# A change to a kernel

A Trainium2 kernel in raw Bass. Each change is traced through the code before it is run; then its result is given, and at the end why.

## The inputs

From the reference program:

~~~python
kernel_name = 'mk_seq_preln_d1_jaxref_r8_f91847'
_drawn_inputs = setup_inputs
def setup_inputs(seed: int=0):
    np.random.seed(seed)
    _w = jnp.asarray
    def _L0_attn_setup():
        import jax, jax.numpy as jnp
        import numpy as np
        H = 8
        LN_EPS = 1e-05
        key = jax.random.key(seed)
        ks = jax.random.split(key, 4)
        B, S, D = (4, 256, 128)
        x = jax.random.normal(ks[0], (B, S, D), dtype=jnp.float32)
        sc = 1.0 / np.sqrt(D)
        Wq = jax.random.normal(ks[1], (D, D), dtype=jnp.float32) * sc
        Wk = jax.random.normal(ks[2], (D, D), dtype=jnp.float32) * sc
        Wv = jax.random.normal(ks[3], (D, D * H), dtype=jnp.float32) * sc
        return {'x': x, 'Wq': Wq, 'bq': jnp.zeros((D,), jnp.float32), 'Wk': Wk, 'bk': jnp.zeros((D,), jnp.float32), 'Wv': Wv, 'bv': jnp.zeros((D * H,), jnp.float32), 'gamma': jnp.ones((D,), jnp.float32), 'beta': jnp.zeros((D,), jnp.float32)}
    _L0_attn_in = _L0_attn_setup()
    def _L0_ffn_setup():
        import jax, jax.numpy as jnp
        import numpy as np
        E = 8
        TOP_K = 2
        D = 128
        DFF = 4 * D
        key = jax.random.key(seed)
        ks = jax.random.split(key, 6)
        b, s = (4, 128)
        x = jax.random.normal(ks[0], (b, s, D), dtype=jnp.float32)
        centroids = jax.random.normal(ks[1], (E, D), dtype=jnp.float32)
        W1 = jax.random.normal(ks[2], (E, D, DFF), dtype=jnp.float32) * (1.0 / np.sqrt(D))
        b1 = jax.random.normal(ks[3], (E, DFF), dtype=jnp.float32) * 0.01
        W2 = jax.random.normal(ks[4], (E, DFF, D), dtype=jnp.float32) * (1.0 / np.sqrt(DFF))
        b2 = jax.random.normal(ks[5], (E, D), dtype=jnp.float32) * 0.01
        return {'x': x, 'centroids': centroids, 'W1': W1, 'b1': b1, 'W2': W2, 'b2': b2}
    _L0_ffn_in = _L0_ffn_setup()
    _d = {'L0_attn_x': _L0_attn_in['x'], 'L0_attn_Wq': _L0_attn_in['Wq'], 'L0_attn_bq': _L0_attn_in['bq'], 'L0_attn_Wk': _L0_attn_in['Wk'], 'L0_attn_bk': _L0_attn_in['bk'], 'L0_attn_Wv': _L0_attn_in['Wv'], 'L0_attn_bv': _L0_attn_in['bv'], 'L0_attn_gamma': _L0_attn_in['gamma'], 'L0_attn_beta': _L0_attn_in['beta'], 'L0_ffn_centroids': _L0_ffn_in['centroids'], 'L0_ffn_W1': _L0_ffn_in['W1'], 'L0_ffn_b1': _L0_ffn_in['b1'], 'L0_ffn_W2': _L0_ffn_in['W2'], 'L0_ffn_b2': _L0_ffn_in['b2']}
    _x0 = _d['L0_attn_x']
    _d['L0_attn_x'] = jax.random.normal(jax.random.fold_in(jax.random.key(seed), 1), (32, 256, 128), dtype=_x0.dtype)
    del _x0
    return _d
def setup_inputs(seed=0):
    import zlib
    import numpy as np
    out = dict(_drawn_inputs(seed))
    spreads = {'L0_attn_bq': (0.0, 0.1),
     'L0_attn_bk': (0.0, 0.8),
     'L0_attn_bv': (0.0, 0.1),
     'L0_attn_gamma': (1.0, 0.2),
     'L0_attn_beta': (0.0, 0.1)}
    factors = {'L0_ffn_b1': 8.0, 'L0_ffn_b2': 8.0}
    for name, (base, spread) in spreads.items():
        noise = np.random.default_rng([zlib.crc32(name.encode()), seed]).standard_normal(out[name].shape)
        drawn = base * np.exp(spread * noise) if base else spread * noise
        out[name] = jnp.asarray(drawn.astype(out[name].dtype))
    for name, factor in factors.items():
        out[name] = (out[name] * factor).astype(out[name].dtype)
    return out
~~~

## The kernel

This version passes the check below. Parts that the changes do not touch are left out, as marked.

~~~python
from contextlib import ExitStack
import concourse.bass as bass
from concourse import mybir
ALU = mybir.AluOpType
ACT = mybir.ActivationFunctionType
AX = mybir.AxisListType
F32 = mybir.dt.float32
F32R = mybir.dt.float32r
BF16 = mybir.dt.bfloat16
I32 = mybir.dt.int32
U32 = mybir.dt.uint32
P = 128
B, S, D = 32, 256, 128
H = 8
DK = D // H
EPS = 1e-5
TILES = B * S // P
RING = 4
M_ROW = 96
E = 8
DFF = 4 * D
FC = DFF // P
TOP_K = 2
SLOTS = 512
ROWS = B * S
REGION = ROWS + SLOTS
FFN_TILES = (ROWS * TOP_K + E * (SLOTS - 1)) // SLOTS
WIDTH = D + 2
def build(nc, x_in, Wq, bq, Wk, bk, Wv, bv, gamma, beta, cent, W1, b1, W2, b2, out):
    with ExitStack() as ctx:
        def sb(name, shape, dt=F32):
            return ctx.enter_context(nc.sbuf_tensor(name, shape, dt))
        def sem(name):
            return ctx.enter_context(nc.semaphore(name))
        X1 = sb("X1", [P, TILES, D])
        q_stack = [sb(f"q_stack{n}", [P, H, S], F32R) for n in range(RING)]
        k_stack = [sb(f"k_stack{n}", [P, H, S], F32R) for n in range(RING)]
        probs = [sb(f"probs{n}", [P, H, 2, S]) for n in range(2)]
        v_aug = [sb(f"v_aug{n}", [P, 4, H, 32]) for n in range(2)]
# ... lines 40 to 45 left out
        xnT = [sb(f"xnT{n}", [P, 512]) for n in range(2)]
        z = sb("z", [P, 4, D])
        row_max = [sb(f"row_max{n}", [P, 2, H]) for n in range(2)]
        neg_maxT = [sb(f"neg_maxT{n}", [H, S], F32R) for n in range(2)]
# ... lines 50 to 60 left out
        ident = sb("ident", [P, P])
        Wq_raw = sb("Wq_raw", [P, D])
        Wk_raw = sb("Wk_raw", [P, D])
        Wq_p = sb("Wq_p", [P, D])
        Wk_p = sb("Wk_p", [P, D])
        Wv_raw = sb("Wv_raw", [P, D * H])
        Wv_s = sb("Wv_s", [P, D])
        bv_raw = sb("bv_raw", [P, D * H])
        bv_s = sb("bv_s", [P, D])
# ... lines 70 to 79 left out
        y_row = [[sb(f"y_row{n}_{k}", [P, 4, WIDTH]) for k in range(TOP_K)] for n in range(2)]
        yT = sb("yT", [P, 512])
        cent_raw = sb("cent_raw", [E, D])
        centT = sb("centT", [P, E])
        expn = sb("expn", [P, 4, E])
# ... lines 85 to 93 left out
        before = sb("before", [P, P], BF16)
# ... lines 95 to 113 left out
        passed = sb("passed", [P, FFN_TILES, E])
        passed_end = sb("passed_end", [P, FFN_TILES, E])
        tile_e = sb("tile_e", [P, FFN_TILES])
        tile_start = sb("tile_start", [P, FFN_TILES])
        tile_k = sb("tile_k", [P, FFN_TILES])
        tile_row = sb("tile_row", [P, FFN_TILES])
        table = sb("table", [P, FFN_TILES, 2], I32)
        pad_start = sb("pad_start", [P, E], I32)
        pad_rows = sb("pad_rows", [P, SLOTS // P, WIDTH])
        slots = nc.dram_tensor("slots", (E * REGION + SLOTS, WIDTH), F32).ap()
        b_all = sb("b_all", [P, E, FC + 1])
        b_cur = [sb(f"b_cur{n}", [P, FC + 1]) for n in range(4)]
# ... lines 126 to 136 stand in the diff
        q_rest_ready, k_rest_ready = sem("q_rest_ready"), sem("k_rest_ready")
        v_rest_ready = sem("v_rest_ready")
        x_loaded = [sem(f"x_loaded{n}") for n in range(2)]
        bn_ready = sem("bn_ready")
        mv_ready = sem("mv_ready")
        var_ready = sem("var_ready")
        rstd_ready = sem("rstd_ready")
        shift_ready, shift2_ready = sem("shift_ready"), sem("shift2_ready")
        z_ready = sem("z_ready")
        zT_ready = sem("zT_ready")
        xnT_ready = sem("xnT_ready")
        q_proj, k_proj, v_proj = sem("q_proj"), sem("k_proj"), sem("v_proj")
        q_hi_ready, q_lo_ready = sem("q_hi_ready"), sem("q_lo_ready")
        k_hi_ready, k_lo_ready = sem("k_hi_ready"), sem("k_lo_ready")
        v_ready = sem("v_ready")
        stack_placed = [sem(f"stack_placed{n}") for n in range(RING)]
        m_placed = [sem(f"m_placed{n}") for n in range(RING)]
        smax_ready = sem("smax_ready")
        smax_reduced = sem("smax_reduced")
        maxT_ready = sem("maxT_ready")
        neg_maxT_ready = sem("neg_maxT_ready")
        st_ready = sem("st_ready")
        exp_done = sem("exp_done")
# ... lines 160 to 181 left out
        centT_psum, centT_ready = sem("centT_psum"), sem("centT_ready")
# ... lines 183 to 188 left out
        yT_psum, yT_ready = sem("yT_psum"), sem("yT_ready")
        logits_ready, expn_ready = sem("logits_ready"), sem("expn_ready")
        gating = sem("gating")
        picked_ready = sem("picked_ready")
        rank_ready = sem("rank_ready")
        filled, slots_known = sem("filled"), sem("slots_known")
        scattered = [[sem(f"scattered{n}_{k}") for k in range(TOP_K)] for n in range(2)]
        GATING = 13
        def wait(eng, s, value):
            if not isinstance(value, int) or value > 0:
                eng.wait_ge(s, value)
        class Period:
            def __init__(self, i, r):
                self.i, self.r, self.fixed = i, r, isinstance(i, int)
                self.odd = r % 2 == 1
            def batch(self, lag):
                o = self.r - lag
                b = self.i * 4 + o
                if self.fixed and not 0 <= b < B:
                    return None
                return b, self.i + o // 4, o % 4
            def pair(self, lead):
                o = self.r + lead
                assert o % 2 == 0
                n = self.i * 2 + o // 2
# ... lines 214 to 219 stand in the diff
            for j in range(-4, 12):
                body(Period(j // 4, j % 4))
            with eng.Fori(3, 7) as i:
                for r in range(4):
                    body(Period(i, r))
            for j in range(28, 40):
                body(Period(j // 4, j % 4))
        def cols(t, first, count):
            pattern = "p h t s -> p (h t s)" if len(t.shape) == 4 else "p h s -> p (h s)"
            return t[:].rearrange(pattern)[:, first * 512:(first + count) * 512]
        w1_raw = [cols(probs[0], n, 1) for n in range(2)]
        w2_raw = [cols(probs[0], 2 + n, 1) for n in range(2)]
        h_f32 = [cols(probs[1], n, 1) for n in range(2)]
        oT = [cols(probs[1], 2 + n, 1) for n in range(2)]
        res = [cols(probs[1], 4 + n, 1) for n in range(2)]
        rows = SLOTS // P * WIDTH
        y_tile = [probs[b][:].rearrange("p h t s -> p (h t s)")[:, c:c + rows].rearrange("p (c w) -> p c w", w=WIDTH)
                  for b, c in ((0, 4 * 512), (0, 4 * 512 + rows), (0, 4 * 512 + 2 * rows), (1, 6 * 512))]
        w1_hi = [cols(q_stack[0], n, 1) for n in range(2)]
        w2_hi = [cols(q_stack[0], 2 + n, 1) for n in range(2)]
        w1_lo = [cols(q_stack[1], n, 1) for n in range(2)]
        w2_lo = [cols(q_stack[1], 2 + n, 1) for n in range(2)]
        y_hi = [cols(q_stack[2], n, 1) for n in range(2)]
# ... lines 243 to 252 stand in the diff
            def tile(self, lead):
                o = self.r + lead
                n = self.i * 4 + o
                if self.fixed and not 0 <= n < FFN_TILES:
                    return None
                return n, self.i + o // 4, o % 4
        def steps(eng, body):
            last = (FFN_TILES - 3) // 4
            for t in range(-2, 4):
                body(Step(t // 4, t % 4))
            with eng.Fori(1, last) as i:
                for r in range(4):
# ... lines 265 to 278 left out
        block = ctx.enter_context(nc.Block())
        @block.sync
        def _(sp):
# ... lines 282 to 286 left out
            sp.dma_start(cent_raw[:], cent).then_inc(cent_loaded, 16)
# ... lines 288 to 290 left out
            sp.dma_start(bq_c[:], bq.rearrange("(h d o) -> d h o", h=H, o=1), allow_slow_non_contiguous=True).then_inc(qk_loaded, 16)
            sp.dma_start(Wk_raw[:], Wk).then_inc(qk_loaded, 16)
            sp.dma_start(bk_c[:], bk.rearrange("(h d o) -> d h o", h=H, o=1), allow_slow_non_contiguous=True).then_inc(qk_loaded, 16)
            load_x(1, 1)
            sp.dma_start(Wv_raw[:], Wv).then_inc(v_loaded, 16)
            sp.dma_start(bv_raw[:], bv.rearrange("(o n) -> o n", o=1).broadcast_to([P, D * H])).then_inc(v_loaded, 16)
            def body(t):
                if not t.odd:
                    p = t.pair(4)
                    if p and not (t.fixed and p[0] < 2):
                        wait(sp, bn_ready, 4 * (p[0] - 1))
                        load_x(*p)
                nb = t.batch(-1)
                if nb:
                    b, bi, slot = nb
                    n = bi * 2 + slot // 2
                    par = (slot // 2) % 2
                    wait(sp, q_lo_ready, n + 1)
                    wait(sp, k_lo_ready, n + 1)
                    if t.fixed and b < RING:
# ... lines 311 to 313 left out
                    half = slice((slot % 2) * S, (slot % 2) * S + S)
                    for part, (qs, ks) in enumerate(((q_hi, k_hi), (q_lo, k_hi), (q_hi, k_lo))):
                        for stack, src in ((q_stack, qs), (k_stack, ks)):
                            sp.dma_start(
                                stack[slot][part * DK:(part + 1) * DK, :, :].rearrange("p h s -> p (h s)").bitcast(F32),
                                src[par][:, half].bitcast(F32)).then_inc(stack_placed[slot], 16)
                nb = t.batch(4)
# ... lines 321 to 365 left out
        def _(pool):
            pool.memset(minus_half[:], -0.5).then_inc(const_ready, 1)
            pool.memset(ident[:], 0.0).then_inc(const_ready, 1)
            pool.wait_ge(const_ready, 2)
            pool.affine_select(out=ident[:], in_=ident[:], compare_op=ALU.not_equal, fill=1.0, base=0,
                               pattern=[[-1, P]], channel_multiplier=1).then_inc(const_ready, 1)
            def set_stack(n):
                pool.memset(k_stack[n][:].bitcast(F32), 1.0).then_inc(k_rest_ready, 1)
            def set_v_and_route():
# ... lines 375 to 388 left out
                pool.memset(pad_rows[:, :, D + 1].bitcast(I32), 2 * ROWS).then_inc(route_const, 1)
# ... lines 390 to 392 left out
            def body(t):
                ln1 = None if t.odd else t.pair(4)
                ln2 = t.pair(-5) if t.odd else None
# ... lines 396 to 401 left out
                if not t.odd and t.pair(2):
                    n, par = t.pair(2)
                    lo_part(n, par, k_f32, k_hi, k_lo, k_hi_ready, k_lo_ready)
                nb = t.batch(3)
                if nb:
                    b, bi, slot = nb
                    par = slot % 2
# ... lines 409 to 416 left out
                if t.odd and t.pair(3):
                    n, par = t.pair(3)
# ... lines 419 to 425 left out
                k, pr = (1, t.pair(-9)) if t.odd else (0, t.pair(-8))
                if pr and not t.odd:
# ... lines 428 to 430 left out
                if pr:
                    n, par_s = pr
                    for c in range(4):
                        pool.indirect_dma_start(slots, bass.IndirectOffsetOnAxis(slot_idx[par_s][:, k, c:c + 1], 0),
                                                y_row[par_s][k][:, c, :], None).then_inc(scattered[par_s][k], 16)
                if t.fixed and t.i == -1:
# ... lines 437 to 464 left out
                        pool.wait_ge(added[o % 2], 64 * ((i + o // 4) * 2 + (o % 4) // 2 + 1))
                    pool.wait_ge(gate_row_ready, n + 1)
                    pool.wait_ge(ticked, B // 2 + n)
                    pool.tensor_tensor(tick[1][:], tick[0][:], tick[0][:], ALU.add).then_inc(ticked, 1)
                    for c in range(SLOTS // P):
                        pool.indirect_dma_start(
                            out_rows, bass.IndirectOffsetOnAxis(gate_row[r][:, c, 1:2].bitcast(I32), 0),
                            res[par][:, c * P:(c + 1) * P], None, bounds_check=last_row, oob_is_err=False,
                            compute_op=ALU.add).then_inc(added[par], 16)
            steps(pool, expert)
            pool.wait_ge(added[0], 64 * ((FFN_TILES + 1) // 2))
            pool.wait_ge(added[1], 64 * (FFN_TILES // 2))
# ... lines 477 to 483 stand in the diff
            act.activation(Wk_p[:].rearrange("p (d h) -> p d h", h=H),
                           Wk_raw[:].rearrange("p (h d) -> p d h", h=H), ACT.Copy).then_inc(qk_ready, 1)
            act.wait_ge(norm_loaded, 2 * 16)
            def exps(t, h):
                nb = t.batch(2)
                if nb:
                    b, bi, slot = nb
# ... lines 491 to 497 stand in the diff
                prep_k = None if t.odd else t.pair(2)
                ry = None if t.odd else t.pair(-6)
                rl = t.pair(-7) if t.odd else None
                for h in range(H):
                    exps(t, h)
                    if h in (0, 1) and prep:
                        n = prep[0]
                        if h == 0:
                            wait(act, shift_ready, n + 1)
                            wait(act, zT_ready, n)
                        for c in range(2 * h, 2 * h + 2):
                            last = act.activation(z[:, c, :], tile_of(n, c), ACT.Identity, bias=shift[:, c:c + 1],
                                                  scale=rstd[:, c:c + 1])
                        if h == 1:
                            last.then_inc(z_ready, 1)
                    if h in (1, 2) and ry:
                        ny, py = ry
                        if h == 1:
                            wait(act, shift2_ready, ny + 1)
                            if not (t.fixed and ny < 2):
                                act.wait_ge(scattered[py][0], 64 * same_parity(t, -6))
                        for c in range(2 * h - 2, 2 * h):
                            last = act.activation(y_row[py][0][:, c, 0:D], tile_of(ny, c), ACT.Identity,
                                                  bias=shift2[:, c:c + 1], scale=rstd2[:, c:c + 1])
                        if h == 2:
                            last.then_inc(y_ready, 1)
# ... lines 524 to 530 stand in the diff
                        wait(act, maxT_ready, b + 1)
# ... lines 532 to 538 stand in the diff
                        act.wait_ge(stack_placed[slot], 96 * (bi + 1))
                        act.dma_start(q_stack[slot][M_ROW:M_ROW + 1, :, :].rearrange("p h s -> p (h s)").bitcast(F32),
                                      neg_maxT[slot % 2][:].bitcast(F32)).then_inc(m_placed[slot], 16)
                    if h == 2 and prep_k:
                        n, par = prep_k
                        wait(act, k_proj, n + 1)
                        wait(act, k_lo_ready, n)
                        act.activation(k_f32[:], ps_proj[:], ACT.Identity, bias=bk_c[:, 0:1])
                        act.activation(k_hi[par][:], ps_proj[:], ACT.Identity, bias=bk_c[:, 0:1]).then_inc(k_hi_ready, 1)
                    if h == 3 and prep:
                        n, par = prep
                        wait(act, zT_ready, n + 1)
                        wait(act, v_proj, n - 1)
                        act.activation(xnT[par][:], ps_proj[:], ACT.Identity, bias=beta_c[:, 0:1],
                                       scale=gamma_c[:, 0:1]).then_inc(xnT_ready, 1)
                    if h == 5 and prep:
                        n, par = prep
                        wait(act, q_proj, n + 1)
                        if not (t.fixed and n < 2):
                            for o in (t.r + 3 - 4, t.r + 3 - 3):
                                act.wait_ge(stack_placed[o % 4], 96 * (t.i + o // 4 + 1))
                        wait(act, q_lo_ready, n)
                        act.activation(q_f32[:], ps_proj[:], ACT.Identity, bias=bq_c[:, 0:1])
                        act.activation(q_hi[par][:], ps_proj[:], ACT.Identity, bias=bq_c[:, 0:1]).then_inc(q_hi_ready, 1)
# ... lines 563 to 569 stand in the diff
                            act.wait_ge(scattered[py][1], 64 * same_parity(t, -6))
                        act.activation(y_row[py][1][:, :, 0:D], y_row[py][0][:, :, 0:D], ACT.Copy).then_inc(y_copied, 1)
            periods(act, body)
            act.wait_ge(table_ready, 1)
            pad(act, range(E // 2))
            act.activation(gelu_first[:], minus_half[:], ACT.Gelu)
            def hidden(t, f):
                if t.tile(0):
                    n, i, r = t.tile(0)
                    par = r % 2
                    if f == 0:
                        act.wait_ge(b_ready, n + 1)
                    act.wait_ge(h_psum, 4 * n + f + 1)
                    if not (t.fixed and 4 * n + f < 2):
                        act.wait_ge(h_lo_ready, 4 * n + f - 1)
                    act.activation(h_f32[f % 2], ps_h[f], ACT.Gelu, bias=b_cur[r][:, f:f + 1]).then_inc(h_f32_ready, 1)
                    if f == 0 and since(n, 2):
                        act.wait_ge(o_psum, n - 1)
                    act.activation(h_hi[par][f], ps_h[f], ACT.Gelu, bias=b_cur[r][:, f:f + 1]).then_inc(h_hi_ready, 1)
            def body_b(t):
                hidden(t, 0)
                if t.tile(1):
                    n, i, r = t.tile(1)
                    act.wait_ge(yT2_psum, n + 1)
                    act.activation(y_hi[r % 2], ps_y, ACT.Copy).then_inc(y_hi_ready, 1)
                hidden(t, 1)
                hidden(t, 2)
                hidden(t, 3)
            steps(act, body_b)
        @block.tensor
# ... lines 600 to 606 stand in the diff
                    b, bi, slot = nb
                    if k == 0:
                        pe.wait_ge(stack_placed[slot], 96 * (bi + 1))
                    sc, hp = k // 4, k % 4
                    wait(pe, smax_reduced, 8 * b + k - 1)
                    for hh in range(2):
                        h = 2 * hp + hh
                        last = pe.matmul(ps_max[k % 2][:, hh, :], q_stack[slot][0:M_ROW, h, sc * P:(sc + 1) * P],
                                         k_stack[slot][0:M_ROW, h, :], start=True, stop=True)
                    last.then_inc(smax_ready, 1)
            def st_unit(t, h):
                nb = t.batch(2)
                if nb:
# ... lines 620 to 628 stand in the diff
                nb = t.batch(lag)
                if nb:
                    b, bi, slot = nb
                    n = bi * 2 + slot // 2
                    if g == 0:
                        if t.fixed and b == 0:
                            pe.wait_ge(v_rest_ready, 2)
                        wait(pe, v_ready, n + 1)
                        wait(pe, att_ready, b)
                    wait(pe, exp_done, 8 * b + 4 * g + 4)
                    for tc in range(2):
                        for j in range(4):
                            h = 4 * g + j
                            last = pe.matmul(ps_av[32 * j:32 * j + 32, g, :],
                                             v_aug[(slot // 2) % 2][:, 2 * (slot % 2) + tc, h, :],
                                             probs[slot % 2][:, h, tc, :], start=(tc == 0), stop=(tc == 1),
                                             tile_position=(0, 32 * j))
                    last.then_inc(av_done, 1)
# ... lines 647 to 653 stand in the diff
                for k in range(8):
                    max_unit(t, k)
                    st_unit(t, k)
                    if k == 1 and t.batch(1):
# ... lines 658 to 667 stand in the diff
                        wait(pe, q_hi_ready, n + 1)
                        pe.matmul(ps_proj[:], Wk_p[:], xnT[par][:], start=True, stop=True).then_inc(k_proj, 1)
                    if k == 2 and rank_n:
# ... lines 671 to 677 stand in the diff
                                             picked[:, c:c + 1, :].to_broadcast([P, 4 - c, E]),
                                             start=False, stop=(c == 3))
                        last.then_inc(rank_ready, 1)
                    if k == 3 and prep:
# ... lines 682 to 687 stand in the diff
                    if k == 5 and prep:
                        n, par = prep
                        if t.fixed and n == 0:
                            pe.wait_ge(qk_ready, 2)
                        wait(pe, xnT_ready, n + 1)
                        pe.matmul(ps_proj[:], Wq_p[:], xnT[par][:], start=True, stop=True).then_inc(q_proj, 1)
# ... lines 694 to 720 stand in the diff
                        av(t, 3, 1)
                    if k == 7:
                        av(t, 2, 0)
            periods(pe, body)
            pe.wait_ge(table_ready, 1)
            def three(o, w_hi, w_lo, x_hi, x_lo, start, stop):
                pe.matmul(o, w_hi, x_hi, start=start, stop=False)
                pe.matmul(o, w_lo, x_hi, start=False, stop=False)
                return pe.matmul(o, w_hi, x_lo, start=False, stop=stop)
            def body_b(t):
                for f in range(FC):
                    part = slice(f * P, (f + 1) * P)
                    if t.tile(0):
# ... lines 734 to 741 left out
                        three(ps_h[f], w1_hi[par][:, part], w1_lo[par][:, part], y_hi[par], y_lo[par],
# ... lines 743 to 756 left out
                    if f == 1 and t.tile(-2):
# ... lines 758 to 761 left out
                        for c in range(SLOTS // P):
                            last = pe.transpose(ps_t[:, c * P:(c + 1) * P], oT[r % 2][:, c * P:(c + 1) * P], ident[:])
                        last.then_inc(o_tok_psum, 1)
                    if f == 0 and t.tile(1):
# ... lines 766 to 769 left out
                        for c in range(SLOTS // P):
                            last = pe.transpose(ps_y[:, c * P:(c + 1) * P], y_tile[r][:, c, 0:D], ident[:])
# ... lines 772 to 774 left out
        def _(dve):
            dve.memset(q_stack[0][:].bitcast(F32), 0.0).then_inc(q_rest_ready, 1)
            def set_up(r):
                for n in (1, 2) if r == 1 else (3,):
                    dve.memset(q_stack[n][:].bitcast(F32), 0.0).then_inc(q_rest_ready, 1)
                if r == 3:
                    dve.wait_ge(v_loaded, 2 * 16)
                    dve.tensor_reduce(Wv_s[:], Wv_raw[:].rearrange("p (n g) -> p n g", g=8), AX.X, ALU.add).then_inc(wv_ready, 1)
                    dve.tensor_reduce(bv_s[:], bv_raw[:].rearrange("p (n g) -> p n g", g=8), AX.X, ALU.add).then_inc(wv_ready, 1)
            def reduce_unit(t, k):
                nb = t.batch(0)
                if nb:
                    b, bi, slot = nb
                    if k == 0:
                        wait(dve, maxT_ready, b - 1)
                    sc, hp = k // 4, k % 4
                    wait(dve, smax_ready, 8 * b + k + 1)
                    dve.tensor_reduce(row_max[slot % 2][:, sc, 2 * hp:2 * hp + 2], ps_max[k % 2][:], AX.X,
                                      ALU.max).then_inc(smax_reduced, 1)
            def own(n, count):
                wait(dve, gating, GATING * n + count)
            def step(ins):
                ins.then_inc(gating, 1)
            def over_e(a):
                return a[:].unsqueeze(2).to_broadcast([P, 4, E])
            def choose(k, n, par):
                if k == 2:
                    wait(dve, expn_ready, n + 1)
                    step(dve.tensor_scalar(den[:], expn[:], 1.0, None, ALU.add))
# ... lines 804 to 809 left out
                    step(last)
                if k == 5:
                    for c in range(4):
                        last = dve.max_index(top_e[:, c, :], top[:, c, :], sig[:, c, :])
                    step(last)
                if k == 6:
                    own(n, 4)
                    step(dve.tensor_copy(top_f[:], top_e[:, :, 0:TOP_K]))
                if k == 7:
                    own(n, 5)
                    for c in range(TOP_K):
                        last = dve.tensor_tensor(chosen[c][:], expert_n[:].unsqueeze(1).to_broadcast([P, 4, E]),
# ... lines 822 to 828 stand in the diff
                    dve.tensor_tensor(picked[:, 0:4, :], chosen[0][:], chosen[1][:], ALU.add).then_inc(picked_ready, 1)
                    step(dve.tensor_tensor(gate_sum[:], top[:, :, 0], top[:, :, 1], ALU.add))
                if k == 2:
                    own(n, 7)
                    step(dve.reciprocal(gate_rcp[:], gate_sum[:]))
                if k == 3:
                    wait(dve, rank_ready, n + 1)
                    wait(dve, filled, n)
                    step(dve.tensor_tensor(slot_all[:], rank[:, 0:4, :], fill[:].unsqueeze(1).to_broadcast([P, 4, E]), ALU.add))
                    own(n, 9)
                    dve.tensor_tensor(fill[:], rank[:, 4, :], fill[:], ALU.add).then_inc(filled, 1)
                if k == 4:
                    wait(dve, y_copied, n + 1)
                    for c in range(TOP_K):
                        dve.tensor_tensor(y_row[par][c][:, :, D], top[:, :, c], gate_rcp[:], ALU.mult)
                        last = dve.tensor_copy(y_row[par][c][:, :, D + 1].bitcast(I32), token[:])
                    step(last)
                if k == 5:
                    own(n, 10)
                    step(dve.tensor_scalar(token[:], token[:], float(4 * P), None, ALU.add))
                    for c in range(TOP_K):
                        last = dve.tensor_tensor(slot_sel[c][:], slot_all[:], chosen[c][:], ALU.mult)
                    step(last)
                if k == 6:
                    own(n, 12)
                    for c in range(TOP_K):
                        last = dve.tensor_reduce(slot_f[:, c, :], slot_sel[c][:], AX.X, ALU.add)
                    step(last)
                if k == 7:
                    own(n, 13)
                    if not (t.fixed and n < 2):
                        for c in range(TOP_K):
                            dve.wait_ge(scattered[par][c], 64 * same_parity(t, -8))
                    dve.tensor_copy(slot_idx[par][:], slot_f[:]).then_inc(slots_known, 1)
# ... lines 863 to 869 stand in the diff
                    if k == 1 and ln1:
                        wait(dve, bn_ready, 4 * ln1[0] + 4)
                    if k == 5 and ln2:
                        wait(dve, bn2_ready, 4 * ln2[0] + 4)
                    if k == 4 and chn:
                        own(chn[0], 2)
                    if k == 5 and chn:
                        own(chn[0], 3)
                    reduce_unit(t, k)
                    if k == 2 and t.fixed and t.i == -1 and t.odd:
                        set_up(t.r)
                    if k == 2 and t.fixed and t.i == t.r == 0:
# ... lines 882 to 884 left out
                    if k == 5 and t.fixed and t.i == t.r == 0:
                        dve.wait_ge(floats_ready, 5)
                    if k == 4 and t.batch(3):
                        b, bi, slot = t.batch(3)
                        par = slot % 2
# ... lines 890 to 893 left out
                    if k == 5 and t.batch(3):
                        wait(dve, att_ready, b + 1)
                        dve.reciprocal(rden[slot % 2][:], att[slot % 2][:, :, :, DK]).then_inc(rden_ready, 1)
# ... lines 897 to 909 left out
                        dve.tensor_scalar(var_e[:], mv[:, :, 1], 1.0 + EPS, EPS * EPS, ALU.mult, ALU.add).then_inc(var_ready, 1)
                    if k == 2 and ln2:
                        n = ln2[0]
                        wait(dve, x1_ready, 2 * n + 2)
                        for c in range(4):
                            dve.bn_stats(bn2[:, c, :], tile_of(n, c)).then_inc(bn2_ready, 1)
                    if k == 5 and ln2:
                        n = ln2[0]
                        for c in range(4):
                            last = dve.bn_aggr(mv2[:, c, :], bn2[:, c, :])
                        last.then_inc(mv2_ready, 1)
                        wait(dve, mv2_ready, n + 1)
# ... lines 922 to 933 stand in the diff
                        choose(k, *chn)
                    if pln:
                        place(k, *pln, t)
            periods(dve, body)
            made = [0]
            def make(ins):
                made[0] += 1
                ins.then_inc(tabling, 1)
                dve.wait_ge(tabling, made[0])
            def over_tiles(a):
                return a[:].unsqueeze(1).to_broadcast([P, FFN_TILES, E])
            dve.wait_ge(filled, B // 2)
# ... lines 946 to 973 left out
            def body_b(t):
# ... lines 975 to 996 left out
                if t.tile(-2):
# ... lines 998 to 1001 left out
                    dve.tensor_tensor(res[r % 2].rearrange("p (c d) -> p c d", d=D),
                                      ps_t.rearrange("p (c d) -> p c d", d=D),
                                      gate_row[r][:, :, 0:1].to_broadcast([P, SLOTS // P, D]),
                                      ALU.mult).then_inc(res_ready, 1)
                hidden_lo(t, 2)
                if t.tile(-1):
# ... lines 1008 to 1011 left out
                    dve.tensor_copy(gate_row[r][:, :, 0], y_tile[r][:, :, D])
                    dve.tensor_copy(gate_row[r][:, :, 1].bitcast(I32), y_tile[r][:, :, D + 1].bitcast(I32)).then_inc(gate_row_ready, 1)
# ... lines 1014 to 1017 left out
def kernel(**inputs):
# ... lines 1019 to 1028 left out
    args.append(nc.dram_tensor("out_0_dram", (B, S, D), F32, kind="ExternalOutput").ap())
# ... lines 1030 to 1032 left out
~~~

## The check

Each version is built for the chip and then run in the instruction-level simulator with its race detector on. The run must end, and the outputs must be finite and agree with the reference within bounds. A version can fail by a data race, a semaphore race, a deadlock, NaN or inf, wrong values, a read of memory that it has not written, or a refusal by the build. The simulator fills memory that was never written with NaN and refuses most reads of bytes that still belong to an earlier tile.

## Change 1, to the kernel above

~~~diff
--- before.py
+++ after.py
@@ -126,11 +126,13 @@
         tick = [sb(f"tick{n}", [P, 1]) for n in range(2)]
         gate_row = [sb(f"gate_row{n}", [P, SLOTS // P, 2]) for n in range(4)]
         ps_max = [ctx.enter_context(nc.psum_tensor(f"ps_max{n}", [P, 2, S], F32)) for n in range(2)]
-        ps_st = [ctx.enter_context(nc.psum_tensor(f"ps_st{n}", [P, 2, S], F32)) for n in range(2)]
+        ps_st = [ctx.enter_context(nc.psum_tensor(f"ps_st{n}", [P, 2, S], F32)) for n in range(3)]
         ps_av = ctx.enter_context(nc.psum_tensor("ps_av", [P, 2, S], F32))
         ps_proj = ctx.enter_context(nc.psum_tensor("ps_proj", [P, 512], F32))
-        ps_mv = ctx.enter_context(nc.psum_tensor("ps_mv", [P, 512], F32))
-        ps_route = ctx.enter_context(nc.psum_tensor("ps_route", [P, 512], F32))
+        ps_small = ctx.enter_context(nc.psum_tensor("ps_small", [P, 512], F32))
+        ps_maxT = ps_small[0:H, 0:S]
+        ps_logits = ps_small[:, S:S + 4 * E]
+        ps_rank = ps_small[:, S + 4 * E:S + 9 * E]
         norm_loaded, qk_loaded, v_loaded = sem("norm_loaded"), sem("qk_loaded"), sem("v_loaded")
         qk_ready, wv_ready = sem("qk_ready"), sem("wv_ready")
         const_ready = sem("const_ready")
@@ -214,6 +216,8 @@
                 if self.fixed and not 0 <= n < B // 2:
                     return None
                 return n, (o // 2) % 2
+        def bank(slot, k):
+            return (8 * slot + k) % 3, 2 if slot == 0 and k < 2 else 3
         def same_parity(t, lead):
             return t.i + (t.r + lead) // 4
         def periods(eng, body):
@@ -243,10 +247,10 @@
         y_lo = [cols(q_stack[2], 2 + n, 1) for n in range(2)]
         h_hi = [[cols(k_stack[n], f, 1) for f in range(FC)] for n in range(2)]
         h_lo = [[cols(k_stack[2 + n], f, 1) for f in range(FC)] for n in range(2)]
-        ps_h = [ps_st[n][:].rearrange("p a s -> p (a s)") for n in range(2)] + [ps_proj[:], ps_mv[:]]
+        ps_h = [ps_st[n][:].rearrange("p a s -> p (a s)") for n in range(2)] + [ps_proj[:], ps_st[2][:].rearrange("p a s -> p (a s)")]
         ps_o = [ps_max[n][:].rearrange("p a s -> p (a s)") for n in range(2)]
         ps_y = ps_av[:].rearrange("p a s -> p (a s)")
-        ps_t = ps_route[:]
+        ps_t = ps_small[:]
         class Step:
             def __init__(self, i, r):
                 self.i, self.r, self.fixed = i, r, isinstance(i, int)
@@ -477,7 +481,7 @@
         @block.scalar
         def _(act):
             act.wait_ge(centT_psum, 1)
-            act.activation(centT[:], ps_route[:, 0:E], ACT.Copy).then_inc(centT_ready, 1)
+            act.activation(centT[:], ps_small[:, 0:E], ACT.Copy).then_inc(centT_ready, 1)
             act.wait_ge(qk_loaded, 4 * 16)
             act.activation(Wq_p[:].rearrange("p (d h) -> p d h", h=H),
                            Wq_raw[:].rearrange("p (h d) -> p d h", h=H), ACT.Copy).then_inc(qk_ready, 1)
@@ -491,7 +495,7 @@
                     if h == 0:
                         wait(act, av_done, 2 * b - 2)
                     wait(act, st_ready, 8 * b + h + 1)
-                    act.activation(probs[slot % 2][:, h, :, :], ps_st[h % 2][:], ACT.Exp,
+                    act.activation(probs[slot % 2][:, h, :, :], ps_st[bank(slot, h)[0]][:], ACT.Exp,
                                    scale=DK ** -0.5).then_inc(exp_done, 1)
             def body(t):
                 prep = t.pair(3) if t.odd else None
@@ -524,7 +528,7 @@
                     if h == 1 and rl:
                         wait(act, logits_ready, rl[0] + 1)
                         wait(act, gating, GATING * rl[0])
-                        act.activation(expn[:], ps_route[:, 0:4 * E].rearrange("p (c e) -> p c e", e=E), ACT.Exp,
+                        act.activation(expn[:], ps_logits.rearrange("p (c e) -> p c e", e=E), ACT.Exp,
                                        scale=-1.0).then_inc(expn_ready, 1)
                     if h == 1 and t.batch(1):
                         b, bi, slot = t.batch(1)
@@ -532,7 +536,7 @@
                         if not (t.fixed and b < 2):
                             o = slot - 2
                             act.wait_ge(m_placed[o % 4], 16 * (bi + o // 4 + 1))
-                        act.activation(neg_maxT[slot % 2][:], ps_mv[0:H, 0:S], ACT.Copy, scale=-1.0).then_inc(neg_maxT_ready, 1)
+                        act.activation(neg_maxT[slot % 2][:], ps_maxT, ACT.Copy, scale=-1.0).then_inc(neg_maxT_ready, 1)
                     if h == 2 and t.batch(1):
                         b, bi, slot = t.batch(1)
                         wait(act, neg_maxT_ready, b + 1)
@@ -563,7 +567,7 @@
                     if h == 5 and ry:
                         ny, py = ry
                         wait(act, yT_psum, ny + 1)
-                        act.activation(yT[:], ps_route[:], ACT.Copy).then_inc(yT_ready, 1)
+                        act.activation(yT[:], ps_proj[:], ACT.Copy).then_inc(yT_ready, 1)
                     if h == 7 and ry:
                         wait(act, y_ready, ny + 1)
                         if not (t.fixed and ny < 2):
@@ -600,7 +604,7 @@
         def _(pe):
             pe.wait_ge(const_ready, 3)
             pe.wait_ge(cent_loaded, 16)
-            pe.transpose(ps_route[:, 0:E], cent_raw[:], ident[0:E, 0:E]).then_inc(centT_psum, 1)
+            pe.transpose(ps_small[:, 0:E], cent_raw[:], ident[0:E, 0:E]).then_inc(centT_psum, 1)
             def max_unit(t, k):
                 nb = t.batch(0)
                 if nb:
@@ -620,9 +624,10 @@
                     b, bi, slot = nb
                     if h == 0:
                         pe.wait_ge(m_placed[slot], 16 * (bi + 1))
-                    wait(pe, exp_done, 8 * b + h - 1)
+                    place, depth = bank(slot, h)
+                    wait(pe, exp_done, 8 * b + h + 1 - depth)
                     for tc in range(2):
-                        last = pe.matmul(ps_st[h % 2][:, tc, :], k_stack[slot][:, h, tc * P:(tc + 1) * P],
+                        last = pe.matmul(ps_st[place][:, tc, :], k_stack[slot][:, h, tc * P:(tc + 1) * P],
                                          q_stack[slot][:, h, :], start=True, stop=True)
                     last.then_inc(st_ready, 1)
             def av(t, lag, g):
@@ -647,7 +652,7 @@
             def body(t):
                 prep = t.pair(3) if t.odd else None
                 prep_k = None if t.odd else t.pair(2)
-                prep_v = None if t.odd else t.pair(0)
+                prep_v = t.pair(-1) if t.odd else None
                 rank_n = None if t.odd else t.pair(-8)
                 route = None if t.odd else t.pair(-6)
                 logits_n = t.pair(-7) if t.odd else None
@@ -658,10 +663,8 @@
                         b, bi, slot = t.batch(1)
                         wait(pe, smax_reduced, 8 * b + 8)
                         wait(pe, neg_maxT_ready, b)
-                        if t.odd and t.pair(-1):
-                            wait(pe, v_ready, t.pair(-1)[0] + 1)
                         for sc in range(2):
-                            last = pe.transpose(ps_mv[0:H, sc * P:(sc + 1) * P], row_max[slot % 2][:, sc, :], ident[:])
+                            last = pe.transpose(ps_maxT[:, sc * P:(sc + 1) * P], row_max[slot % 2][:, sc, :], ident[:])
                         last.then_inc(maxT_ready, 1)
                     if k == 2 and prep_k:
                         n, par = prep_k
@@ -671,7 +674,8 @@
                         if t.fixed and rank_n[0] == 0:
                             pe.wait_ge(route_const, 7)
                         wait(pe, picked_ready, rank_n[0] + 1)
-                        rank = ps_route[:, 0:5 * E]
+                        wait(pe, filled, rank_n[0])
+                        rank = ps_rank
                         pe.matmul(rank, before[:], picked[:].rearrange("p c e -> p (c e)"), start=True, stop=False)
                         for c in range(4):
                             last = pe.matmul(rank[:, (c + 1) * E:5 * E], ones_bf[:],
@@ -682,6 +686,8 @@
                         n, par = prep
                         wait(pe, z_ready, n + 1)
                         wait(pe, k_hi_ready, n)
+                        if prep_v:
+                            wait(pe, v_ready, prep_v[0] + 1)
                         for c in range(4):
                             last = pe.transpose(ps_proj[:, c * P:(c + 1) * P], z[:, c, :], ident[:])
                         last.then_inc(zT_ready, 1)
@@ -694,27 +700,30 @@
                     if k == 5 and route:
                         ny, py = route
                         wait(pe, y_ready, ny + 1)
-                        if rank_n:
-                            wait(pe, filled, rank_n[0] + 1)
-                        elif ny > 0:
-                            wait(pe, expn_ready, ny)
+                        if prep_k:
+                            wait(pe, k_hi_ready, prep_k[0] + 1)
+                        elif t.pair(0):
+                            wait(pe, v_ready, t.pair(0)[0])
                         for c in range(4):
-                            last = pe.transpose(ps_route[:, c * P:(c + 1) * P], y_row[py][0][:, c, 0:D], ident[:])
+                            last = pe.transpose(ps_proj[:, c * P:(c + 1) * P], y_row[py][0][:, c, 0:D], ident[:])
                         last.then_inc(yT_psum, 1)
                     if k == 0 and logits_n:
                         wait(pe, yT_ready, logits_n[0] + 1)
+                        wait(pe, expn_ready, logits_n[0])
                         for c in range(4):
-                            last = pe.matmul(ps_route[:, c * E:(c + 1) * E], yT[:, c * P:(c + 1) * P], centT[:],
+                            last = pe.matmul(ps_logits[:, c * E:(c + 1) * E], yT[:, c * P:(c + 1) * P], centT[:],
                                              start=True, stop=True)
                         last.then_inc(logits_ready, 1)
-                    if k == 4 and prep_v:
+                    if k == 0 and prep_v:
                         n, par = prep_v
                         if t.fixed and n == 0:
                             pe.wait_ge(wv_ready, 2)
-                        if t.batch(1):
-                            wait(pe, neg_maxT_ready, t.batch(1)[0] + 1)
+                        if logits_n:
+                            wait(pe, yT_ready, logits_n[0] + 1)
+                        elif t.pair(1):
+                            wait(pe, k_hi_ready, t.pair(1)[0] + 1)
                         for c in range(4):
-                            last = pe.matmul(ps_mv[:, c * P:(c + 1) * P], xnT[par][:, c * P:(c + 1) * P], Wv_s[:],
+                            last = pe.matmul(ps_proj[:, c * P:(c + 1) * P], xnT[par][:, c * P:(c + 1) * P], Wv_s[:],
                                              start=True, stop=True)
                         last.then_inc(v_proj, 1)
                     if k == 2:
@@ -822,7 +831,7 @@
                                                  top_f[:, :, c:c + 1].to_broadcast([P, 4, E]), ALU.is_equal)
                     step(last)
             def place(k, n, par, t):
-                rank = ps_route[:, 0:5 * E].rearrange("p (c e) -> p c e", e=E)
+                rank = ps_rank.rearrange("p (c e) -> p c e", e=E)
                 if k == 0:
                     own(n, 6)
                     wait(dve, rank_ready, n)
@@ -863,7 +872,7 @@
             def body(t):
                 ln1 = None if t.odd else t.pair(4)
                 ln2 = t.pair(-5) if t.odd else None
-                prep_v = None if t.odd else t.pair(0)
+                prep_v = t.pair(-1) if t.odd else None
                 chn = t.pair(-7) if t.odd else None
                 pln = None if t.odd else t.pair(-8)
                 for k in range(8):
@@ -922,12 +931,12 @@
                         wait(dve, shift2_ready, n)
                         dve.tensor_scalar(neg_mean2[:], mv2[:, :, 0], -1.0, None, ALU.mult)
                         dve.tensor_scalar(var2[:], mv2[:, :, 1], EPS, None, ALU.add).then_inc(var2_ready, 1)
-                    if k == 6 and prep_v:
+                    if k == 1 and prep_v:
                         n, par = prep_v
                         wait(dve, v_proj, n + 1)
                         wait(dve, av_done, 4 * n - 4)
                         dve.tensor_tensor(v_aug[par][:, :, :, 0:DK],
-                                          ps_mv[:].rearrange("p (c h d) -> p c h d", c=4, h=H),
+                                          ps_proj[:].rearrange("p (c h d) -> p c h d", c=4, h=H),
                                           bv_s[:].rearrange("p (o h d) -> p o h d", o=1, h=H).to_broadcast([P, 4, H, DK]),
                                           ALU.add).then_inc(v_ready, 1)
                     if chn:
~~~

### Trace

1. The hunks, in order.
- PSUM: `ps_st` goes from 2 to 3 tensors. `ps_mv` and `ps_route` are replaced by `ps_small`, holding `ps_maxT` (partitions 0:8, columns 0:256), `ps_logits` (256:288) and `ps_rank` (288:328).
- New helper `bank(slot, k)`.
- `ps_h[3]` becomes `ps_st[2]`, and `ps_t` becomes `ps_small`.
- The centroid transpose and its copy use `ps_small`.
- ScalarE: exps read `ps_st[bank]`, `expn` reads `ps_logits`, `neg_maxT` reads `ps_maxT`, `yT` reads `ps_proj`.
- TensorE: `st_unit` gets a new bank and `exp_done` wait. `prep_v` moves to odd periods at k==0, into `ps_proj`. The max transpose loses its `v_ready` wait. The rank matmul gains `filled`, the z transpose gains `v_ready`. The y transpose goes to `ps_proj` with new waits. The logits gain `expn_ready`.
- VectorE: `place` reads `ps_rank`, and the V add moves to odd k==1.

2. Space: 2+3+1+1+1 = 8 tensors of 2 KiB per partition, exactly 8 banks. All new operands are fp32 PSUM on TensorE, ScalarE or VectorE, which is legal.

3. Does the rotation overwrite an unread `ps_st`?
- Slot 0 uses banks 0,1,2,0,1,2,0,1. Slot 1 starts at 8%3 = 2. Slot 3 covers 24..31: 0,1,2,0,1,2,0,1.
- After slot 3, slot 0 k=0 takes bank 0, last used two units back (slot 3 k=6). Depth 2 gives `exp_done >= 8b-1`, which covers it.
- k=1 takes bank 1 and waits 8b. k=2 takes bank 2 with depth 3 and waits 8b, more than the needed 8b-2.
- Middle trip b=5, h=0: wait 38, which is the exp of unit 37, and (8·0+5)%3 = 2 for b=4, h=5. Correct.
- `slot` is a Python int, and `exps` uses the same function. The rotation holds.

4. Users of `ps_proj`, with period j: even j has the K projection (k2) and the y transpose (k5); odd j has the V projection (k0), the z transpose (k3) and the Q projection (k5).
- K after Q: `wait(pe, q_hi_ready, n + 1)`.
- y transpose after the K read: `k_hi_ready >= prep_k[0]+1`. At j=30, `prep_k` is 16, so None, and `v_ready >= 15` covers the V add of j=29. At j=32 and later `pair(0)` is None. At j=32 the V add of j=31 (n=15) is not covered through `av(t,2,0)` at j=31 or earlier `v_ready` waits: at j=32, k=2, `av(t,3,1)` has g=1 and no such wait, and `av(t,2,0)` at j=31 serves b=29, n=14, `v_ready >= 15` only.
- That leaves a question: is the V add with n=15 (VectorE, j=31, k1) ordered before the y transpose at j=32, k5? `max_unit` at j=31, k=7 waits `smax_reduced >= 8·31+6`, raised by reduces issued after the add. The transpose at j=32, k==1 waits `smax_reduced >= 256`. The Trainium skill's PSUM page states that the VectorE queue is strict FIFO, so the add's reads lie before those reduces. Closed by `smax_reduced`.
- V projection after the `yT` read: `yT_ready`. Early on, `k_hi_ready >= pair(1)+1`: at j=1 that is 2, the K read of j=0.
- z transpose after the V add: the new `v_ready` wait. All of these pairs are closed.

5. Does the later V break its consumers? n = (j-1)/2. Batch 2n first needs it in `av(t,2,0)` at j=2n+2, one period after production.
- The add waits `av_done >= 4n-4`. The last use of the old `v_aug[par]` is batch 2n-3, g=1, at j=2n, k2, count 2(2n-3)+2 = 4n-4. It matches and lies in the past.
- `xnT[par]` is overwritten for pair n+2 at j=2n+1, h==3, under `v_proj >= (n+2)-1`, raised at k0 of that period. No cycle forms: TensorE k0 needs only the previous period's ScalarE work.

6. `ps_small` now holds three streams in one bank. The Trainium skill's PSUM page says two engines on one bank × quadrant collide even at disjoint columns, reads included. `ps_maxT` lies in quadrant 0, and the other two cover all quadrants.

Odd period, j=7 first (logits n=0):
- TensorE writes the logits at k0 and increments `logits_ready`.
- TensorE at k==1 writes `ps_maxT` after `smax_reduced >= 8b+8` and `neg_maxT_ready >= b`, b=6. Both come from period 6 work.
- ScalarE at h==1 waits `logits_ready` and `gating`, then reads `ps_logits` into `expn`.

Is the `expn` read ordered against the max transposes? The transposes wait on no `expn_ready`. Between the logits and the transposes, TensorE waits `smax_reduced >= 8·7+1-1` (VectorE), and `exp_done >= 8·5+1+1-3 = 39` in `st_unit(t,1)`. That last count belongs to the previous period, before `expn`. In the other direction, `wait(act, maxT_ready, b + 1)` stands after the `expn` activation. Its preceding wait, `st_ready >= 8b+2`, comes from `st_unit(t,1)`, issued just before the transposes. Both are released by nearly the same event. A TensorE write and a ScalarE read of one bank × quadrant are therefore unordered, and likely to overlap in time.

7. Even period, j=8 (rank n=0). The rank matmuls at k2 wait `picked_ready` and `filled >= n`. ScalarE reads `ps_maxT` at h==1 after `maxT_ready`.
- TensorE's k2 waits `exp_done >= 8·6+2+1-3 = 48` (slot 2, depth 3), again from the previous period. Nothing printed on TensorE before the rank matmuls waits `neg_maxT_ready >= b+1`.
- The condition in lines 671 to 677 shows only the waits quoted and, for rank n=0, `route_const`. The rank write into columns 288:328 and the read of 0:256 are unordered in quadrant 0.
- VectorE's read of `rank` at k3 is likewise not ordered against ScalarE's copy by any printed wait.

8. Written-bits. The rank group's first matmul has `start=True` and covers all 40 columns. Its accumulating matmuls follow with no other TensorE write between, so the sums stay right. Later `start=True` writes clear bits, not data.

9. First use of `ps_small`: `centT` is copied from columns 0:8 at the start. The first max transpose is at j=1. ScalarE's `k_hi_ready` increments come after that copy in its queue and are waited on earlier. Closed.

10. Expert phase: the banks of `ps_h[3]` and `ps_t` remain distinct from the others, and the phase starts behind `table_ready`. Lines 734 to 769 are partly left out.

11. Weighing. Byte-level hazards on `ps_st`, `ps_proj`, `ps_logits` and `ps_rank` are each closed by a quoted wait, and no cycle appears. What remains is the shared bank: the `expn` read against the max transposes at j=7 comes first, then the rank matmuls against the `neg_maxT` copy at j=8. Both lack ordering on every trip, though they touch disjoint columns. The forecast is a PSUM bank conflict.

Verdict before the run: it fails with a data race (chance of passing: 30 in 100).

### Result

The version failed with a data race.

~~~text
PsumBankConflict: PSUM bank conflict (core 0): Activation READ(ps_small) and the earlier PE WRITE(ps_small) both use PSUM bank 7, partitions 0-31, and nothing orders them: the earlier instruction is PE instruction #341 and engine Activation is only synchronized with PE instructions through #339.
Prior Instruction I-3969 :  PE Matmult out=[dt.float32@ps_small_set+128:[[512, 8], [1, 128]]] in=[dt.float32@ident_set:[[128, 128], [1, 128]], dt.float32@row_max0_set+8:[[16, 128], [1, 8]]] start_tensor_calc=True stop_tensor_calc=True is_transpose=True tile_size=(128, 32) tile_position=(0, 0)  update:S[maxT_ready]++1
Current Instruction I-2289 : ACT Activation wait:S[logits_ready]>=1 out=[dt.float32@expn_set:[[32, 128], [1, 32]]] in=[dt.float32@ps_small_set+256:[[512, 128], [1, 32]], 0, -1, 0] func=ActivationFunctionType.Exp  update:S[expn_ready]++1
~~~

## Trying a fix

Step 6 found it: PE #341 is the `ps_maxT` transpose, and the ScalarE `expn` read knows only #339. Step 7 adds rank against `neg_maxT`. Late logits likewise lack the removed `filled` ordering against VectorE's rank reads. TensorE must wait `expn_ready`, `neg_maxT_ready` and `filled` respectively.

~~~diff
--- before.py
+++ after.py
@@ -664,4 +664,6 @@
                         wait(pe, smax_reduced, 8 * b + 8)
                         wait(pe, neg_maxT_ready, b)
+                        if logits_n:
+                            wait(pe, expn_ready, logits_n[0] + 1)
                         for sc in range(2):
                             last = pe.transpose(ps_maxT[:, sc * P:(sc + 1) * P], row_max[slot % 2][:, sc, :], ident[:])
@@ -676,4 +678,6 @@
                         wait(pe, picked_ready, rank_n[0] + 1)
                         wait(pe, filled, rank_n[0])
+                        if t.batch(1):
+                            wait(pe, neg_maxT_ready, t.batch(1)[0] + 1)
                         rank = ps_rank
                         pe.matmul(rank, before[:], picked[:].rearrange("p c e -> p (c e)"), start=True, stop=False)
@@ -711,4 +715,5 @@
                         wait(pe, yT_ready, logits_n[0] + 1)
                         wait(pe, expn_ready, logits_n[0])
+                        wait(pe, filled, logits_n[0])
                         for c in range(4):
                             last = pe.matmul(ps_logits[:, c * E:(c + 1) * E], yT[:, c * P:(c + 1) * P], centT[:],
~~~

Each write into `ps_small` now follows the other engines' earlier reads; `rank_ready` also orders VectorE after the `neg_maxT` copy. The new risk is a deadlock. The `expn` read needs `st_ready` from `st_unit(t, 1)`, issued before the transposes, and the copy needs `maxT_ready` from k==1, before rank at k==2; `filled` comes from the period before. No cycle appears. A hidden conflict in left-out lines or in `ps_proj` remains possible, but a pass is likelier. Chance of passing: 85 in 100.

The patched version passed the check.

The pass confirms that the reported pair is ordered and that the three waits bring no deadlock; the patched version was not run on a chip. The waits cure the fault and keep the bank rotation and `ps_small`. No run tested the `neg_maxT_ready` or `filled` hunk alone. Given up is the freedom of the max transposes to run beside `expn`. They could instead stand at k == 2 in odd periods, behind the same wait.

## Why change 1 failed

The deciding rule comes from the Trainium skill's PSUM page: two engines may not share a bank and quadrant unordered, even at disjoint columns. Before the change the logits lay in `ps_route` and the maxima in `ps_mv`, separate banks. By that page a chip would raise `PSUM_COLLISION` and could read wrong logits where the accesses overlap (not run).

The trace in hindsight. Step 6 decided it, naming the reported pair. Its counts hold: `max_unit(t, 1)` waits `smax_reduced >= 56` between the logits and the transposes (k == 0 waits 55, before the logits), and `st_unit(t, 1)` waits `exp_done` for 40+2-3 = 39 (slot 1, depth 3). Step 9 holds: TensorE first waits `k_hi_ready >= 1` at k == 3 of j=-1 (`prep` with n=1), before the transpose at j=1; the patched version adds nothing there. Step 7's "lines 671 to 677" rested on diff lines that are printed. The trace did not examine the logits against VectorE's rank reads of the period before; from j=33 on no `smax_reduced` wait orders them, and the patched version does so with `filled`. Step 10 rested on left-out lines. The result settles that unordered accesses by two engines to disjoint columns of one bank and quadrant are refused.

To carry over. When several PSUM tensors are merged into column ranges of one bank, list every access by TensorE, ScalarE and VectorE to that bank and quadrant, and find the wait that orders each cross-engine pair; disjoint columns order nothing.
